# A change to a kernel

A Trainium2 kernel in raw Bass. Each change is traced through the code before it is run; then its result is given, and at the end why.

## The inputs

From the reference program:

~~~python
kernel_name = 'mk_xattn_ffn_d2_seqx_r4_b40b0f'
~~~

The reference program's inputs, by name, type and shape:

~~~text
x: float32 [2, 1024, 256]
ctx_1024: float32 [2, 77, 256]
mask_BxS2_bf1: bool [2, 77]
L0_xattn_Wq: float32 [256, 256]
L0_xattn_bq: float32 [256]
L0_xattn_Wk: float32 [256, 256]
L0_xattn_bk: float32 [256]
L0_xattn_Wv: float32 [256, 256]
L0_xattn_bv: float32 [256]
L0_xattn_Wo: float32 [256, 256]
L0_xattn_bo: float32 [256]
L0_xattn_rk_table: float32 [257, 16]
L0_xattn_rv_table: float32 [257, 16]
L0_ffn_router_weight: float32 [8, 256]
L0_ffn_router_bias: float32 [8]
L0_ffn_gate_up_proj: float32 [8, 256, 1024]
L0_ffn_gate_up_bias: float32 [8, 1024]
L0_ffn_down_proj: float32 [8, 512, 256]
L0_ffn_down_bias: float32 [8, 256]
L1_xattn_ln_x_g: float32 [256]
L1_xattn_ln_x_b: float32 [256]
L1_xattn_ln_l_g: float32 [256]
L1_xattn_ln_l_b: float32 [256]
L1_xattn_qn_g: float32 [64]
L1_xattn_kn_g: float32 [64]
L1_xattn_Wq: float32 [256, 1024]
L1_xattn_Wkv: float32 [256, 2048]
L1_xattn_Wout: float32 [1024, 256]
L1_xattn_bout: float32 [256]
L1_ffn_Wg: float32 [256, 8]
L1_ffn_W1: float32 [8, 256, 1024]
L1_ffn_b1: float32 [8, 1024]
L1_ffn_W2: float32 [8, 1024, 256]
L1_ffn_b2: float32 [8, 256]
~~~

## The kernel

This version passes the check below. Parts that the changes do not touch are left out, as marked.

~~~python
from contextlib import ExitStack, contextmanager
import concourse.bass as bass
from concourse import mybir
import numpy as np
F32 = mybir.dt.float32
F32R = mybir.dt.float32r
BF16 = mybir.dt.bfloat16
I32 = mybir.dt.int32
U32 = mybir.dt.uint32
U8 = mybir.dt.uint8
ALU = mybir.AluOpType
ACT = mybir.ActivationFunctionType
AX = mybir.AxisListType
P = 128
BATCH, SEQ, E = 2, 1024, 256
CTX = 77
TOKENS = BATCH * SEQ
TILES = TOKENS // P
EC = E // P
# ... lines 20 to 25 left out
LN_GROUP = 4
# ... lines 27 to 33 left out
BANK = 512
NE = 8
TOPK = 2
SLOT_COLS = TOPK * TILES
BLOCKS = (TOPK * TOKENS + NE * (P - 1)) // P
DUMP = TOPK * TOKENS
H1, D1 = 16, 64
KEYS = SEQ + CTX
KT_TILES = SEQ // P + 1
PAIRS = H1 // 2
# ... lines 44 to 48 left out
class Steps:
    def __init__(self, engine, sem):
        self.engine, self.sem, self.n = engine, sem, 0
    def mark(self, ins):
        self.n += 1
        return ins.then_inc(self.sem, 1)
    def after(self, ins):
        self.mark(ins)
        self.engine.wait_ge(self.sem, self.n)
def layer_norm(nc, name, src, dst, ident, dstT=None, gain=None, shift=None, store=None):
    with phase(nc) as ctx:
        sb = lambda n, s, d=F32: ctx.enter_context(nc.sbuf_tensor(f"{name}_{n}", s, d))
        sem = lambda n: nc.alloc_semaphore(f"{name}_{n}")
# ... lines 62 to 67 left out
        stats_done, moments_done, variance_done = sem("stats_done"), sem("moments_done"), sem("variance_done")
        exponent_set, rstd_done, dst_done = sem("exponent_set"), sem("rstd_done"), sem("dst_done")
        turned_done, copied = sem("turned_done"), sem("copied")
        block = ctx.enter_context(nc.Block())
        @block.vector
        def _(dve):
            def moments_of(g):
                tiles = range(g * LN_GROUP, (g + 1) * LN_GROUP)
                for t in tiles:
                    nc.vector.bn_stats(stats[:, t, :], src[:, t, :]).then_inc(stats_done, 1)
# ... lines 78 to 80 left out
                dve.wait_ge(moments_done, tiles.stop)
                cols = slice(tiles.start, tiles.stop)
                nc.vector.tensor_scalar(variance[:, cols], moments[:, cols, 1], LN_EPS, None, ALU.add).then_inc(variance_done, 1)
            moments_of(0)
            for g in range(TILES // LN_GROUP):
# ... lines 86 to 88 left out
                for t in range(g * LN_GROUP, (g + 1) * LN_GROUP):
                    nc.vector.tensor_scalar(dst[:, t, :], src[:, t, :], moments[:, t, 0:1], rstd[:, t:t + 1],
                                            ALU.subtract, ALU.mult).then_inc(dst_done, 1)
        @block.gpsimd
        def _(pool):
            nc.gpsimd.memset(exponent[:, :], -0.5).then_inc(exponent_set, 1)
            pool.wait_ge(exponent_set, 1)
            for g in range(TILES // LN_GROUP):
                pool.wait_ge(variance_done, g + 1)
                cols = slice(g * LN_GROUP, (g + 1) * LN_GROUP)
                nc.gpsimd.tensor_tensor(rstd[:, cols], variance[:, cols], exponent[:, cols], ALU.pow).then_inc(rstd_done, 1)
# ... lines 100 to 109 left out
        def _(act):
            for t in range(TILES if dstT is not None else 0):
                act.wait_ge(turned_done, t + 1)
                cols = slice(t * P, (t + 1) * P)
                if gain is None:
                    nc.scalar.activation(dstT[:, :, cols], turned[t % 4][:, :, :], ACT.Copy).then_inc(copied, 1)
# ... lines 116 to 127 left out
def load_residual(nc, x, ident_in, xres, ident):
    with phase(nc) as ctx:
# ... lines 130 to 132 left out
        def _(sp):
            sp.dma_start(xres[:, :, :], x.rearrange("b (t p) e -> p (b t) e", p=P)).then_inc(x_loaded, 16)
            sp.dma_start(ident[:, :], ident_in).then_inc(x_loaded, 16)
            sp.wait_ge(x_loaded, 32)
def layer0_attention(nc, I, xres, ident):
    with phase(nc) as ctx:
        sb = lambda n, s, d=F32: ctx.enter_context(nc.sbuf_tensor(f"a0_{n}", s, d))
        sem = lambda n: nc.alloc_semaphore(f"a0_{n}")
# ... lines 141 to 144 left out
        QT = sb("QT", [P, EC, TOKENS])
# ... lines 146 to 154 left out
        with ExitStack() as c2:
            sb2 = lambda n, s, d=F32: c2.enter_context(nc.sbuf_tensor(f"a0p_{n}", s, d))
# ... lines 157 to 169 left out
            with nc.Block() as block:
                @block.sync
                def _(sp):
# ... lines 173 to 177 left out
                    sp.dma_start(bv[:, :], I["L0_xattn_bv"].to_broadcast([CTX, E])).then_inc(loaded, 16)
                    sp.dma_start(rv0[:, :], I["rv_far"].to_broadcast([CTX, E])).then_inc(loaded, 16)
                    sp.dma_start(bo[:, :], I["L0_xattn_bo"].to_broadcast([P, E])).then_inc(loaded, 16)
# ... lines 181 to 188 left out
            step, bias_ready, tails = sem2("step"), sem2("bias_ready"), sem2("tails")
# ... lines 190 to 227 left out
            def _(act):
# ... lines 229 to 233 left out
                for g in range(EC):
                    for n in range(TOKENS // BANK):
                        i = g * (TOKENS // BANK) + n
                        act.wait_ge(q_done, i + 1)
                        nc.scalar.activation(QT[:, g, n * BANK:(n + 1) * BANK], pq[i % 4][:, :], ACT.Identity,
                                             bias=bqs[:, g:g + 1], scale=D0 ** -0.5).then_inc(q_out, 1)
            @block.vector
            def _(dve):
# ... lines 242 to 245 left out
                nc.vector.tensor_scalar(bqs[:, :], bq[:, :], D0 ** -0.5, None, ALU.mult).then_inc(bias_ready, 1)
# ... lines 247 to 270 left out
        GB = GROUP // 2
        SB = H0 // GB
# ... lines 273 to 289 left out
        ps = ctx.enter_context(nc.psum_tensor("a0_ps", [P, SB, BANK], F32))
        pt = [ctx.enter_context(nc.psum_tensor(f"a0_pt{i}", [P, TURN, P], F32)) for i in range(2)]
        po = ctx.enter_context(nc.psum_tensor("a0_po", [P, H0, V0], F32))
        py = ctx.enter_context(nc.psum_tensor("a0_py", [P, BANK], F32))
        d_done, d_out = sem("d_done"), sem("d_out")
        d_stored = [sem(f"d_stored{i}") for i in range(2)]
        d_back = [sem(f"d_back{n}") for n in range(NN)]
        p_back = [sem(f"p_back{n}") for n in range(NN)]
        s_done, s_shift, p_done = (sem(n) for n in ("s_done", "s_shift", "p_done"))
        p_stored, t_done, t_out, pt_used = (sem(n) for n in ("p_stored", "t_done", "t_out", "pt_used"))
        o_out, ot_done, ot_out, y_done, y_out = (sem(n) for n in ("o_out", "ot_done", "ot_out", "y_done", "y_out"))
        step = sem("step")
# ... lines 302 to 321 left out
        for h in range(H0):
            for c in range(h * CTX // P, ((h + 1) * CTX - 1) // P + 1):
                lo, hi = max(h * CTX, c * P), min((h + 1) * CTX, (c + 1) * P)
# ... lines 325 to 327 left out
        padded, v_placed = sem("padded"), sem("v_placed")
# ... lines 329 to 453 left out
        def _(act):
            for k in range(NN * DGROUPS):
# ... lines 456 to 460 left out
                nc.scalar.activation(dist[:, n % 2, :, h:h + DHEADS].rearrange("p j h -> p h j"),
                                     ps[:, k % SB, 0:DHEADS * BAND].rearrange("p (h j) -> p h j", h=DHEADS),
                                     ACT.Copy).then_inc(d_out, 1)
# ... lines 464 to 472 left out
            for n, (i, r, blocks) in enumerate(ROUNDS):
# ... lines 474 to 477 left out
                nc.scalar.activation(probT[0:rows, n % 2, 0:k, :], pt[n % 2][0:rows, 0:k, :], ACT.Copy).then_inc(t_out, 1)
                if r == 2:
                    if i:
# ... lines 481 to 483 left out
                        nc.scalar.activation(OT[:, :, :], py[:, 0:E].rearrange("p (c n) -> p c n", c=EC),
                                             ACT.Copy).then_inc(ot_out, 1)
# ... lines 486 to 490 left out
            nc.scalar.activation(OT[:, :, :], py[:, 0:E].rearrange("p (c n) -> p c n", c=EC), ACT.Copy).then_inc(ot_out, 1)
        @block.vector
        def _(dve):
            s = Steps(dve, step)
            nc.vector.memset(prob[:, :, H0 * CTX:], 0.0).then_inc(padded, 1)
            def shift(i):
                t = soft_order[i]
                dve.wait_ge(s_done, i + 1)
                src = ps[:, :, 0:GB * CTX].rearrange("p b (h k) -> p b h k", h=GB)
                if t in near_tiles:
# ... lines 501 to 506 left out
                    src = biased[:, :, :].rearrange("p (b h) k -> p b h k", b=SB)
# ... lines 508 to 510 left out
                nc.vector.tensor_tensor(
                    shifted[:, :, :].rearrange("p (b h) k -> p b h k", b=SB), src,
                    peak[:, i % 2, :].rearrange("p (b h) -> p b h", b=SB).unsqueeze(3).to_broadcast([P, SB, GB, CTX]),
                    ALU.subtract).then_inc(s_shift, 1)
            def normalise(i):
# ... lines 516 to 519 left out
                nc.vector.tensor_tensor(O[:, :, :], po[:, :, 0:D0],
                                        rsum[:, :].unsqueeze(2).to_broadcast([P, H0, D0]), ALU.mult).then_inc(o_out, 1)
# ... lines 522 to 537 left out
def route(nc, name, layer, xnT, lists, constants, constants_loaded, refill):
    with phase(nc) as ctx:
        sb = lambda n, s, d=F32: ctx.enter_context(nc.sbuf_tensor(f"{name}_{n}", s, d))
        sem = lambda n: nc.alloc_semaphore(f"{name}_{n}")
        Wr, br, iota, lane, before = constants
# ... lines 543 to 552 left out
        first = sb("first", [P, TILES])
# ... lines 554 to 562 left out
        part = sb("part", [P, 2, SLOT_COLS], I32)
# ... lines 564 to 578 left out
        step, shifted, exps = sem("step"), sem("shifted"), sem("exps")
        logits_done, masks_done, counts_done, hot_done, inverse_done = (
            sem(n) for n in ("logits_done", "masks_done", "counts_done", "hot_done", "inverse_done"))
# ... lines 582 to 608 left out
        def _(dve):
# ... lines 610 to 624 left out
            v.tensor_tensor(less[:, :, :], logits[:, :, :], top[:, :, 0:1].to_broadcast([P, TILES, NE]),
                            ALU.subtract).then_inc(shifted, 1)
            v.tensor_tensor(gap[:, :], top[:, :, 1], top[:, :, 0], ALU.subtract).then_inc(shifted, 1)
# ... lines 628 to 648 left out
            src, k = 0, 1
            while k < SLOT_COLS:
# ... lines 651 to 653 left out
                src, k = 1 - src, 2 * k
# ... lines 655 to 660 left out
            src, k = 0, 1
            while k < NE:
# ... lines 663 to 665 left out
                src, k = 1 - src, 2 * k
# ... lines 667 to 702 left out
def experts(nc, name, layer, ident, lists, xn_rows, y_rows, up, down, bup, bdown, weights_ready, ff):
    FC = ff // P
    UP = E * 4
    def reached(engine, sem, value):
        if not isinstance(value, int) or value > 0:
            engine.wait_ge(sem, value)
    with phase(nc) as ctx:
        sb = lambda n, s, d=F32: ctx.enter_context(nc.sbuf_tensor(f"{name}_{n}", s, d))
        sem = lambda n: nc.alloc_semaphore(f"{name}_{n}")
        ps = lambda n, s: ctx.enter_context(nc.psum_tensor(f"{name}_{n}", s, F32))
# ... lines 713 to 722 left out
        py = ps("py", [P, BANK])
        gathered = [sem(f"gathered{q}") for q in range(GATHERS)]
        scattered = sem("scattered")
        xT_done, xT_out, h_done, h_out, a_done, aT_done, aT_out, y_done, y_out = (
            sem(n) for n in ("xT_done", "xT_out", "h_done", "h_out", "a_done", "aT_done", "aT_out", "y_done", "y_out"))
        step, gate_ready, sig_ready = sem("step"), sem("gate_ready"), sem("sig_ready")
# ... lines 729 to 759 left out
        def _(pe):
# ... lines 761 to 766 left out
            def body(s, r):
# ... lines 768 to 771 left out
                if within(s):
# ... lines 773 to 775 left out
                    for half in range(UP // BANK):
                        for c in range(EC):
                            cols = slice(half * BANK, (half + 1) * BANK)
# ... lines 779 to 801 left out
        def _(act):
            def copy_x(b):
                act.wait_ge(xT_done, b + 1)
                reached(act, h_done, b)
                nc.scalar.activation(xT[:, :, :], pxT[:, 0:E].rearrange("p (c n) -> p c n", c=EC), ACT.Copy).then_inc(xT_out, 1)
            def body(s, r):
# ... lines 808 to 810 left out
                if within(s - 1):
                    act.wait_ge(aT_done, s)
                    reached(act, y_done, s - 2)
                    nc.scalar.activation(aT[:, 1 - q, :, :], paT[:, 0:FC, :], ACT.Copy).then_inc(aT_out, 1)
                if within(s + 1):
                    copy_x(s + 1)
                if within(s):
# ... lines 818 to 820 left out
                    else:
                        act.wait_ge(gate_ready, s + 1)
                        reached(act, a_done, s)
                        nc.scalar.activation(sig[:, :], h[:, q, 0:ff], ACT.Sigmoid, scale=1.702).then_inc(sig_ready, 1)
            steps(act, body)
        @block.vector
        def _(dve):
            v = nc.vector
            dve.wait_ge(weights_ready[0], weights_ready[1])
            def body(s, r):
                q = r % 2
                if within(s):
# ... lines 833 to 837 left out
                    if layer == 0:
# ... lines 839 to 843 left out
                        v.tensor_tensor(a[:, q, :], h[:, q, 0:ff], sig[:, :], ALU.mult).then_inc(step, 1)
                        dve.wait_ge(step, s * 2 + 2)
                        v.scalar_tensor_tensor(a[:, q, :], h[:, q, ff:], 1.0, a[:, q, :], ALU.add, ALU.mult).then_inc(a_done, 1)
# ... lines 847 to 853 left out
def combine(nc, name, gates, y_rows, xres, out=None):
    with phase(nc) as ctx:
        got = [ctx.enter_context(nc.sbuf_tensor(f"{name}_got{i}", [P, TOPK, E], F32)) for i in range(4)]
        loaded = [nc.alloc_semaphore(f"{name}_loaded{i}") for i in range(4)]
        added, half = nc.alloc_semaphore(f"{name}_added"), nc.alloc_semaphore(f"{name}_half")
# ... lines 859 to 868 left out
        def _(act):
            if out is not None:
                tiles = out.rearrange("b (t p) e -> (b t) p e", p=P)
                for t in range(TILES):
                    act.wait_ge(added, t + 1)
                    act.dma_start(tiles[t], xres[:, t, :]).then_inc(stored, 16)
                act.wait_ge(stored, 16 * TILES)
        @block.vector
        def _(dve):
            for t in range(TILES):
                dve.wait_ge(loaded[t % 4], 16 * (t // 4 + 1))
                nc.vector.scalar_tensor_tensor(xres[:, t, :], got[t % 4][:, 0, :], gates[:, 0, t:t + 1], xres[:, t, :],
                                               ALU.mult, ALU.add).then_inc(half, 1)
                dve.wait_ge(half, t + 1)
                nc.vector.scalar_tensor_tensor(xres[:, t, :], got[t % 4][:, 1, :], gates[:, 1, t:t + 1], xres[:, t, :],
                                               ALU.mult, ALU.add).then_inc(added, 1)
def mixture(nc, I, xres, ident, layer, out=None):
# ... lines 886 to 893 left out
    with phase(nc) as ctx:
        gates = ctx.enter_context(nc.sbuf_tensor(f"{name}_gates", [P, TOPK, TILES], F32))
        with ExitStack() as c2:
            sb = lambda n, s, d=F32: c2.enter_context(nc.sbuf_tensor(f"{name}_{n}", s, d))
            sem = lambda n: nc.alloc_semaphore(f"{name}_{n}")
            lists = {"gates": gates, "gather": sb("gather", [P, BLOCKS], U32), "scatter": sb("scatter", [P, BLOCKS], U32),
                     "expert": sb("expert", [P, BLOCKS], I32)}
            constants_loaded, weights_loaded, rows_stored = sem("constants_loaded"), sem("weights_loaded"), sem("rows_stored")
# ... lines 902 to 917 left out
            def refill(sp, logits_done, inverse_done):
# ... lines 919 to 923 left out
                sp.dma_start(bdown[:, :, :].rearrange("p e n -> p (e n)"),
                             I[wbdown].to_broadcast([P, NE * E])).then_inc(weights_loaded, 16)
# ... lines 926 to 929 left out
            with nc.Block() as block:
                @block.sync
                def _(sp):
                    for dst, src in constants:
                        sp.dma_start(dst, src).then_inc(constants_loaded, 16)
                    for e in range(NE):
                        sp.dma_start(up[:, e], I[wup][e].rearrange("(c p) n -> p c n", p=P)).then_inc(weights_loaded, 16)
                    sp.dma_start(bup[:, :, :].rearrange("p e n -> p (e n)"),
                                 I[wbup].to_broadcast([P, NE * E * 4])).then_inc(weights_loaded, 16)
                    load_down(sp, range(NE - 2 * lent))
            layer_norm(nc, f"{name}ln", xres, xn, ident, xnT, store=(xn_rows, rows_stored))
            route(nc, f"{name}r", layer, xnT, lists, (Wr, br, iota, lane, before), (constants_loaded, 16 * len(constants)), refill)
            c3.close()
            experts(nc, f"{name}e", layer, ident, lists, xn_rows, y_rows, up, down, bup, bdown,
                    (weights_loaded, 16 * (2 * NE + 2)), ff)
        combine(nc, f"{name}c", gates, y_rows, xres, out)
class Pair:
    def __init__(self, g, b, hp, parity):
        self.g, self.b, self.hp, self.parity = g, b, hp, parity
    def previous(self):
        if isinstance(self.g, int):
            return Pair(self.g - 1, *divmod(self.g - 1, PAIRS), 1 - self.parity) if self.g else None
        return Pair(self.g - 1, self.b, self.hp - 1, 1 - self.parity)
    def next(self):
        if isinstance(self.g, int):
            return Pair(self.g + 1, *divmod(self.g + 1, PAIRS), 1 - self.parity) if self.g + 1 < BATCH * PAIRS else None
        return Pair(self.g + 1, self.b, self.hp + 1, 1 - self.parity)
UNITS = 2 * (SEQ // P)
GROUPS = UNITS // 4
# ... lines 959 to 968 stand in the diff
    return (pair, u + by) if u + by < UNITS else (pair.next(), u + by - UNITS)
def group_before(pair, u, by):
    gi = u // 4 - by
    return (pair, gi) if gi >= 0 else (pair.previous(), gi + GROUPS)
def all_pairs(engine, body):
    for b in range(BATCH):
        first, last = b * PAIRS, (b + 1) * PAIRS - 1
        body(Pair(first, b, 0, 0))
        with engine.Fori(0, PAIRS // 2 - 1) as i:
            for r in (1, 2):
                body(Pair(i * 2 + (first + r), b, i * 2 + r, r % 2))
        body(Pair(last, b, PAIRS - 1, (PAIRS - 1) % 2))
def layer1_attention(nc, I, xres, ident):
    with phase(nc) as outer:
        OC = H1 * D1 // P
# ... lines 984 to 986 left out
        sb = lambda n, s, d=F32: attn.enter_context(nc.sbuf_tensor(f"a1_{n}", s, d))
        sem = lambda n: nc.alloc_semaphore(f"a1_{n}")
# ... lines 989 to 991 left out
        gamma = sb("gamma", [P, 1])
        maskf = sb("maskf", [P, BATCH, CTX])
        with ExitStack() as c2:
            sb2 = lambda n, s, d=F32: c2.enter_context(nc.sbuf_tensor(f"a1n_{n}", s, d))
# ... lines 996 to 1007 left out
            var, expo, rstd = sb2("var", [CTX, BATCH]), sb2("expo", [CTX, BATCH]), sb2("rstd", [CTX, BATCH])
# ... lines 1009 to 1012 left out
            with nc.Block() as block:
                @block.sync
                def _(sp):
                    for dst, src in ((lng, "ln_l_g"), (lnb, "ln_l_b"), (cng, "ln_x_g"), (cnb, "ln_x_b")):
                        sp.dma_start(dst[:, :], I[f"L1_xattn_{src}"]).then_inc(loaded, 16)
                    sp.dma_start(qg[:, :], I["L1_xattn_qn_g"]).then_inc(loaded, 16)
                    sp.dma_start(kg[:, :], I["L1_xattn_kn_g"]).then_inc(loaded, 16)
                    sp.dma_start(mask[:, :, :].rearrange("p b k -> p (b k)"),
                                 I["mask"].to_broadcast([P, BATCH * CTX])).then_inc(loaded, 16)
# ... lines 1022 to 1024 left out
                    sp.dma_start(bout[:, :], I["L1_xattn_bout"].to_broadcast([P, E])).then_inc(w_out_loaded, 16)
                    sp.wait_ge(loaded, 144)
                @block.gpsimd
                def _(pool):
# ... lines 1029 to 1031 left out
                    nc.gpsimd.tensor_tensor(rstd[:, :], var[:, :], expo[:, :], ALU.pow).then_inc(rstd_done, 1)
                @block.vector
                def _(dve):
# ... lines 1035 to 1045 left out
                    v.tensor_scalar(var[:, :], moments[:, :, 1], LN_EPS, None, ALU.add).then_inc(var_done, 1)
                    dve.wait_ge(rstd_done, 1)
                    for b in range(BATCH):
                        v.tensor_scalar(cn[:, b, :], c[:, b, :], moments[:, b, 0:1], rstd[:, b:b + 1],
                                        ALU.subtract, ALU.mult).then_inc(cn_done, 1)
# ... lines 1051 to 1066 left out
            with nc.Block() as block:
                @block.vector
                def _(dve):
# ... lines 1070 to 1072 left out
                    for e in range(EC):
                        x = ctxT[:, e, :].rearrange("p (b k) -> p b k", b=BATCH)
                        y = stand_in[:, e, :].rearrange("p (b k) -> p b k", b=BATCH)
                        first = latT[:, e, :].rearrange("p (b s) -> p b s", b=BATCH)[:, :, 0:1].to_broadcast([P, BATCH, CTX])
                        s.mark(v.tensor_tensor(x, x, maskf[:, :, :], ALU.mult))
                        s.after(v.tensor_tensor(y, first, maskn[:, :, :], ALU.mult))
                        s.after(v.tensor_tensor(x, x, y, ALU.add))
        W2 = KEYS + 1
        S = SEQ // P
        KHL = sb("KHL", [P, 2, 2, 2, W2], F32R)
        QHL = sb("QHL", [P, 2, 2, SEQ], F32R)
        V = sb("V", [P, 2, KT_TILES, 2, D1])
        W = sb("W", [P, 2, 3, EC, P])
        knat, qnat = sb("knat", [P, KT_TILES, P]), sb("qnat", [P, S, P])
        square = sb("square", [P, KT_TILES, P])
        kvar, qvar = sb("kvar", [P, KT_TILES * 2]), sb("qvar", [P, S * 2])
# ... lines 1089 to 1096 stand in the diff
        probT = sb("probT", [P, 2, KT_TILES, 2, 2 * P])
        part_peak = sb("part_peak", [P, 2, 2])
        latent_sum = sb("latent_sum", [P, 2])
        masked = sb("masked", [P, CTX])
        rsum = sb("rsum", [P, 2, 2, 2])
        rwide = sb("rwide", [P, 2, 2, D1])
        rT = sb("rT", [P, 2 * P])
        OT = sb("OT", [P, 2 * P])
        slot = [attn.enter_context(nc.psum_tensor(f"a1_slot{i}", [P, 3 * BANK], F32)) for i in range(2)]
        side = attn.enter_context(nc.psum_tensor("a1_side", [P, BANK], F32))
        po = attn.enter_context(nc.psum_tensor("a1_po", [P, BANK], F32))
        po_t = po[:, 0:2 * P]
        sums, py = slot[0][:, SEQ + P:SEQ + 3 * P], slot[1][:, SEQ + P:SEQ + P + E]
        filled, act_freed, dve_freed = sem("filled"), sem("act_freed"), sem("dve_freed")
        set_up, padded, squared, bounded, powered, scaled, summed = (
            sem(n) for n in ("set_up", "padded", "squared", "bounded", "powered", "scaled", "summed"))
        high, qhigh, qlow, bank_filled, part_peaked, peaked = (
            sem(n) for n in ("high", "qhigh", "qlow", "bank_filled", "part_peaked", "peaked"))
# ... lines 1115 to 1120 stand in the diff
        HALF = S // 2
        block = attn.enter_context(nc.Block())
        @block.sync
        def _(sp):
            def load_weights(hp, parity):
                sp.dma_start(W[:, parity].rearrange("p i c n -> p (i c n)"),
                             I["L1_xattn_Wpair"][bass.ds(hp, 1)].rearrange("a p i c n -> p (a i c n)")
# ... lines 1128 to 1137 stand in the diff
        @block.gpsimd
        def _(pool):
            g_ = nc.gpsimd
            g_.memset(expo[:, :], -0.5).then_inc(set_up, 1)
            g_.memset(one[:, :], 1.0).then_inc(set_up, 1)
            g_.memset(knat[:, KT_TILES - 1, :], 0.0).then_inc(set_up, 1)
# ... lines 1144 to 1151 stand in the diff
                    g_.tensor_tensor(sq, nat[:, :, :], nat[:, :, :], ALU.mult).then_inc(squared, 1)
                    pool.wait_ge(squared, n * 2 + (j + 1))
                    half, folds = sq.rearrange("p t (h d) -> p (t h) d", h=2), FOLDS
                    for k in range(folds):
                        w = D1 >> (k + 1)
                        g_.tensor_tensor(half[:, :, 0:w], half[:, :, 0:w], half[:, :, w:2 * w], ALU.add).then_inc(summed, 1)
                        if k + 1 < folds:
                            pool.wait_ge(summed, (n * 2 + j) * folds + (k + 1))
# ... lines 1160 to 1181 stand in the diff
                             ALU.add).then_inc(based, 1)
            body(Pair(1, 0, 0, 1), False)
            with pool.Fori(1, BATCH * PAIRS // 2) as i:
                for r in range(2):
                    body(Pair(i * 2 + r, 0, 0, r), False)
        @block.tensor
        def _(pe):
            t_ = nc.tensor
            def project(out, x, i, parity):
                for c in range(EC):
                    ins = t_.matmul(out, x[:, c, :], W[:, parity, i, c, :], start=c == 0, stop=c == EC - 1)
                return ins
            def piece(pair, step):
                k = PIECES.index(step)
                if k or not (isinstance(pair.g, int) and pair.g == 0):
                    before = PIECES[k - 1]
                    owner = pair if k else Pair(pair.g - 1, 0, 0, 0)
                    if before in COPIED:
                        pe.wait_ge(act_freed, count(owner, before, COPIED))
                    else:
                        pe.wait_ge(dve_freed, count(owner, before, SPLIT))
                if k == 0:
                    pe.wait_ge(w_loaded[pair.parity], (pair.g - pair.parity) * 8 + 16)
                b, par = pair.b, pair.parity
                ctx = ctxT[:, :, b * CTX:(b + 1) * CTX]
                lo = HALF if step.endswith("b") else 0
# ... lines 1208 to 1237 stand in the diff
                        ins = t_.matmul(out[:, lo:hi], q, KHL[:, pair.parity, h, part, lo:hi],
                                        start=part == 0, stop=part == 1)
                    ins.then_inc(bank_filled, 1)
            def turn(pair, u):
                out = slot[u % 2]
                t_.transpose(out[0:CTX, SEQ:SEQ + P], prob[:, u % 2, SEQ:KEYS], ident[:, :]).then_inc(turned, 1)
                for j in range(S):
                    ins = t_.transpose(out[:, j * P:(j + 1) * P], prob[:, u % 2, j * P:(j + 1) * P], ident[:, :])
                    if j % HALF == HALF - 1:
                        ins.then_inc(turned, 1)
            def weigh(pair, gi, part):
                if part == 0:
                    pe.wait_ge(probT_act, pair.g * UNITS + (gi + 1) * 4)
                    pe.wait_ge(probT_dve, pair.g * UNITS + (gi + 1) * 4)
                    if gi or not (isinstance(pair.g, int) and pair.g == 0):
                        pe.wait_ge(normalised, pair.g * GROUPS + gi)
                    if gi == 0:
                        pe.wait_ge(act_freed, count(pair, "Vb", COPIED))
                for j in PARTS[part]:
                    rows = P if j < S else CTX
                    for h in range(2):
                        ins = t_.matmul(po_t[h * D1:(h + 1) * D1, :], V[0:rows, pair.parity, j, h, :], probT[0:rows, gi % 2, j, h, :],
                                        start=j == PARTS[0][0], stop=j == PARTS[-1][-1])
                if part == len(PARTS) - 1:
                    ins.then_inc(weighed, 1)
            def turn_sums(pair, gi):
                pe.wait_ge(widened, pair.g * GROUPS + (gi + 1))
                for t in range(2):
                    ins = t_.transpose(sums[:, t * P:(t + 1) * P],
                                       rwide[:, t, :, :].rearrange("p h d -> p (h d)"), ident[:, :])
                ins.then_inc(r_turned, 1)
            def project_outputs(pair, gi, t):
                if t == 0:
                    pe.wait_ge(normalised, pair.g * GROUPS + (gi + 1))
                t_.matmul(py, OT[:, t * P:(t + 1) * P], Wout[:, bass.ds(pair.hp, 1), :].rearrange("p a n -> p (a n)"),
                          start=True, stop=True).then_inc(y_done, 1)
            start = Pair(0, 0, 0, 0)
            for step in PIECES:
                piece(start, step)
            pe.wait_ge(padded, 10)
            score(start, 0)
            score(start, 1)
            pe.wait_ge(w_out_loaded, 32)
            def body(pair):
# ... lines 1282 to 1289 stand in the diff
                    if u % 4 == 2 and one_before[0]:
                        turn_sums(*one_before)
                    turn(pair, u)
                    if one_before[0]:
                        weigh(*one_before, u % 4)
                    nxt = ahead(pair, u, 2)
                    if nxt[0]:
                        pe.wait_ge(probT_act, pair.g * UNITS + (u + 1))
                        pe.wait_ge(probT_dve, pair.g * UNITS + (u + 1))
                        score(*nxt)
            all_pairs(pe, body)
            last = Pair(BATCH * PAIRS - 1, BATCH - 1, PAIRS - 1, (PAIRS - 1) % 2)
            pe.wait_ge(probT_act, BATCH * PAIRS * UNITS)
            turn_sums(last, GROUPS - 1)
            project_outputs(last, GROUPS - 2, 0)
            for part in range(len(PARTS)):
                weigh(last, GROUPS - 1, part)
            for gi, t in ((GROUPS - 2, 1), (GROUPS - 1, 0), (GROUPS - 1, 1)):
                pe.wait_ge(added, BATCH * PAIRS * GROUPS * 2 - (GROUPS - gi) * 2 + t)
                project_outputs(last, gi, t)
        @block.scalar
        def _(act):
            a_ = nc.scalar
            def piece(pair, step):
                act.wait_ge(filled, count(pair, step, PIECES))
                first = isinstance(pair.g, int) and pair.g == 0
                lo = HALF if step.endswith("b") else 0
                half = side[:, :].rearrange("p (t h d) -> p t h d", h=2, d=D1)
# ... lines 1318 to 1333 stand in the diff
                    a_.activation(K[0:CTX, S], half[0:CTX, 0], ACT.Copy)
                    a_.activation(Vp[0:CTX, S], half[0:CTX, 1], ACT.Identity,
# ... lines 1336 to 1346 stand in the diff
                a_.activation(prob[:, u % 2, 0:SEQ], slot[u % 2][:, 0:SEQ], ACT.Exp, bias=bias, accum_out=latent_sum[:, u % 2:u % 2 + 1])
                a_.activation(prob[:, u % 2, SEQ:KEYS], slot[u % 2][:, SEQ:KEYS], ACT.Exp, bias=bias).then_inc(exped, 1)
            def copy_rest(pair, u):
                one_before, two_before = group_before(pair, u, 1), group_before(pair, u, 2)
                if u % 2 == 1 and two_before[0]:
                    act.wait_ge(added, (two_before[0].g * GROUPS + two_before[1]) * 2 + (u // 2 % 2 + 1))
                if u % 4 == 2 and one_before[0]:
                    act.wait_ge(r_out, one_before[0].g * GROUPS + (one_before[1] + 1))
                act.wait_ge(turned, (pair.g * UNITS + u) * 3 + 3)
                t, h = tile_head(u)
                a_.activation(probT[:, u // 4 % 2, HALF:KT_TILES, h, u % 2 * P:(u % 2 + 1) * P],
                              slot[u % 2][:, HALF * P:KT_TILES * P].rearrange("p (t q) -> p t q", q=P), ACT.Copy).then_inc(probT_act, 1)
            start = Pair(0, 0, 0, 0)
            for step in PIECES:
                piece(start, step)
            exponentials(start, 0)
# ... lines 1363 to 1370 stand in the diff
                        exponentials(*nxt)
            all_pairs(act, body)
        @block.vector
        def _(dve):
            v = nc.vector
            for p in range(2):
                for h in range(2):
                    for part in range(2):
                        v.memset(KHL[:, p, h, part, KEYS:W2].bitcast(F32), 0.0).then_inc(padded, 1)
            for i in range(2):
                v.memset(slot[i][:, 2 * BANK:], 0.0).then_inc(padded, 1)
            def peak(pair, u):
                n = (pair.g * UNITS + u) * 3
                part = part_peak[:, u % 2, :]
                for i, (lo, hi, banks) in enumerate(((0, BANK, 1), (BANK, KEYS, 3))):
                    dve.wait_ge(bank_filled, n + banks)
                    v.tensor_reduce(part[:, i:i + 1], slot[u % 2][:, lo:hi], AX.X, ALU.max).then_inc(part_peaked, 1)
# ... lines 1388 to 1406 stand in the diff
                    v.tensor_scalar(var[:, :], sums[:, :, 0], D1 * 1e-16, None, ALU.max).then_inc(bounded, 1)
            def copy_first(pair, u):
                dve.wait_ge(turned, (pair.g * UNITS + u) * 3 + 2)
                t, h = tile_head(u)
                v.tensor_copy(probT[:, u // 4 % 2, 0:HALF, h, u % 2 * P:(u % 2 + 1) * P],
                              slot[u % 2][:, 0:HALF * P].rearrange("p (t q) -> p t q", q=P)).then_inc(probT_dve, 1)
            def row_sum(pair, u):
                dve.wait_ge(exped, pair.g * UNITS + (u + 1))
                if u or not (isinstance(pair.g, int) and pair.g == 0):
                    dve.wait_ge(row_summed, pair.g * UNITS + u)
                t, h = tile_head(u)
                v.tensor_tensor_reduce(masked[:, :], prob[:, u % 2, SEQ:KEYS], maskf[:, pair.b, :], 1.0,
                                       latent_sum[:, u % 2:u % 2 + 1], ALU.mult, ALU.add,
                                       accum_out=rsum[:, u // 4 % 2, u % 2, h:h + 1]).then_inc(row_summed, 1)
            def invert(pair, gi):
# ... lines 1422 to 1425 left out
                v.tensor_copy(rwide[:, :, :, :], r.unsqueeze(3).to_broadcast([P, 2, 2, D1])).then_inc(widened, 1)
# ... lines 1427 to 1429 left out
            def normalise(pair, gi):
                dve.wait_ge(r_out, pair.g * GROUPS + (gi + 1))
                dve.wait_ge(weighed, pair.g * GROUPS + (gi + 1))
                v.tensor_tensor(OT[:, :], po_t, rT[:, :], ALU.mult).then_inc(normalised, 1)
            def add_outputs(pair, gi, t):
                dve.wait_ge(y_done, (pair.g * GROUPS + gi) * 2 + (t + 1))
                x = xres[:, pair.b * S + 2 * gi + t, :]
                v.tensor_tensor(x, x, py, ALU.add).then_inc(added, 1)
            start = Pair(0, 0, 0, 0)
            for step in PIECES:
                piece(start, step)
                bound(start, step)
            peak(start, 0)
            peak(start, 1)
            dve.wait_ge(based, 1)
            def body(pair):
                after = pair.next()
                for u in range(UNITS):
# ... lines 1448 to 1455 stand in the diff
                    if u % 4 == 2 and one_before[0]:
                        dve.wait_ge(turned, (pair.g * UNITS + u) * 3 + 1)
                        copy_sums(*one_before)
                    copy_first(pair, u)
                    row_sum(pair, u)
                    if u % 4 == 3:
                        invert(pair, u // 4)
# ... lines 1463 to 1470 stand in the diff
            dve.wait_ge(normalised, BATCH * PAIRS * GROUPS - 1)
            copy_sums(last, GROUPS - 1)
            for t in range(2):
                add_outputs(last, GROUPS - 2, t)
            normalise(last, GROUPS - 1)
            for t in range(2):
                add_outputs(last, GROUPS - 1, t)
            dve.wait_ge(added, BATCH * PAIRS * GROUPS * 2)
        attn.close()
def layer0_mixture(nc, I, xres, ident):
    mixture(nc, I, xres, ident, 0)
def layer1_mixture(nc, I, xres, ident, out=None):
    mixture(nc, I, xres, ident, 1, out)
PHASES = [layer0_attention, layer0_mixture, layer1_attention, layer1_mixture]
def lay_out(inputs):
    a = {n: np.asarray(v) for n, v in inputs.items()}
    out = {"x": a["x"], "ident": np.eye(P, dtype=np.float32)}
# ... lines 1488 to 1522 left out
def program(nc, I, out):
    with ExitStack() as ctx:
        xres = ctx.enter_context(nc.sbuf_tensor("xres", [P, TILES, E], F32))
        ident = ctx.enter_context(nc.sbuf_tensor("ident", [P, P], F32))
# ... lines 1527 to 1542 left out
~~~

## The check

Each version is built for the chip and then run in the instruction-level simulator with its race detector on. The run must end, and the outputs must be finite and agree with the reference within bounds. A version can fail by a data race, a semaphore race, a deadlock, NaN or inf, wrong values, a read of memory that it has not written, or a refusal by the build. The simulator fills memory that was never written with NaN and refuses most reads of bytes that still belong to an earlier tile.

## Change 1, to the kernel above

~~~diff
--- before.py
+++ after.py
@@ -959,10 +959,11 @@
 def tile_head(u):
     return u // 4 * 2 + u % 2, u // 2 % 2
 PARTS = [[8, 0], [1, 2], [3, 4], [5, 6, 7]]
-PIECES = ["Ka", "Kb", "c", "Qa", "Qb", "Va", "Vb", "K0a", "K0b", "K1a", "K1b", "Kc", "Q0a", "Q1a", "Q0b", "Q1b"]
-QUERY_TURNS = ["Q0a", "Q1a", "Q0b", "Q1b"]
-COPIED = ["Ka", "Kb", "c", "Qa", "Qb", "Va", "Vb"] + QUERY_TURNS
-SPLIT = [p for p in PIECES if p not in COPIED]
+PIECES = ["Ka", "Kb", "c", "Qa", "Qb", "Va", "Vb", "Kta", "Ktb", "Ktc", "Qta", "Qtb"]
+QUERY_TURNS = ["Qta", "Qtb"]
+SPLIT = ["Kta", "Ktb", "Ktc"]
+COPIED = [p for p in PIECES if p not in SPLIT]
+PIECE_OF = dict(enumerate(PIECES[:10] + [None] + QUERY_TURNS))
 def count(pair, step, steps):
     return pair.g * len(steps) + (steps.index(step) + 1)
 def ahead(pair, u, by):
@@ -1089,8 +1090,8 @@
         kinv, qinv = sb("kinv", [P, KT_TILES * 2]), sb("qinv", [P, S * 2])
         expo = sb("expo", [P, KT_TILES * 2])
         one = sb("one", [P, 1])
-        kdup = sb("kdup", [P, KT_TILES, 2, 2, D1])
-        qdup = sb("qdup", [P, S, 2, 2, D1])
+        KT = sb("KT", [P, 2, KEYS], F32R)
+        QT = sb("QT", [P, 2, SEQ], F32R)
         qgam = sb("qgam", [P, 2, BANK])
         npeak = sb("npeak", [P, 2])
         prob = sb("prob", [P, 2, KEYS])
@@ -1115,6 +1116,7 @@
         exped, turned, probT_act, probT_dve, row_summed, inverted, widened, r_turned, r_out = (
             sem(n) for n in ("exped", "turned", "probT_act", "probT_dve", "row_summed", "inverted", "widened", "r_turned", "r_out"))
         weighed, normalised, y_done, added, based = (sem(n) for n in ("weighed", "normalised", "y_done", "added", "based"))
+        k_spread, q_spread = sem("k_spread"), sem("q_spread")
         w_loaded = [sem(f"w_loaded{i}") for i in range(2)]
         NSET = 3
         FOLDS = D1.bit_length() - 1
@@ -1128,10 +1130,25 @@
                              ).then_inc(w_loaded[parity], 16)
             for i in range(2):
                 load_weights(i, i)
+            def spread_keys(pair):
+                sp.wait_ge(dve_freed, count(pair, "Ktc", SPLIT))
+                for h in range(2):
+                    for half in range(2):
+                        sp.dma_start(KHL[half * D1:(half + 1) * D1, pair.parity, h, :, 0:KEYS].bitcast(F32),
+                                     KT[h * D1:(h + 1) * D1, :, :].bitcast(F32)).then_inc(k_spread, 16)
+            def spread_queries(pair, k):
+                sp.wait_ge(qlow, pair.g * 2 + (k + 1))
+                for h in range(2):
+                    for part in range(2):
+                        sp.dma_start(QHL[part * D1:(part + 1) * D1, pair.parity, h, k * BANK:(k + 1) * BANK].bitcast(F32),
+                                     QT[h * D1:(h + 1) * D1, part, k * BANK:(k + 1) * BANK].bitcast(F32)).then_inc(q_spread, 16)
             def body(pair):
                 if not isinstance(pair.g, int) or pair.g + 2 < BATCH * PAIRS:
-                    sp.wait_ge(filled, count(pair, PIECES[-1], PIECES))
+                    sp.wait_ge(filled, count(pair, "Vb", PIECES))
                     load_weights((pair.hp + 2) % PAIRS if isinstance(pair.g, int) else pair.hp + 2, pair.parity)
+                spread_keys(pair)
+                for k in range(2):
+                    spread_queries(pair, k)
             all_pairs(sp, body)
             sp.wait_ge(w_loaded[0], 16 * (BATCH * PAIRS // 2 + 1))
             sp.wait_ge(w_loaded[1], 16 * (BATCH * PAIRS // 2))
@@ -1144,8 +1161,7 @@
             pool.wait_ge(set_up, NSET)
             def body(pair, first):
                 n = pair.g
-                for j, (nat, dup, var, inv, step, last) in enumerate(((knat, kdup, kvar, kinv, "c", "Kc"),
-                                                                      (qnat, qdup, qvar, qinv, "Qb", "Q1b"))):
+                for j, (nat, var, inv, step) in enumerate(((knat, kvar, kinv, "c"), (qnat, qvar, qinv, "Qb"))):
                     tiles = nat.shape[1]
                     pool.wait_ge(act_freed, count(pair, step, COPIED))
                     sq = square[:, 0:tiles, :]
@@ -1160,22 +1176,16 @@
                     pool.wait_ge(bounded, n * 2 + (j + 1))
                     g_.tensor_tensor(inv[:, :], var[:, :], expo[:, 0:2 * tiles], ALU.pow).then_inc(powered, 1)
                     pool.wait_ge(powered, n * 2 + (j + 1))
-                    if not first:
-                        pool.wait_ge(filled, count(Pair(pair.g - 1, 0, 0, 0), last, PIECES))
-                    for h in range(2):
-                        src = nat[:, :, h * D1:(h + 1) * D1]
-                        scale = inv[:, :].rearrange("p (t h) -> p t h", h=2)[:, :, h:h + 1].to_broadcast([P, tiles, D1])
-                        for d in range(2):
-                            ins = g_.tensor_tensor(dup[:, :, h, d, :], src, scale, ALU.mult)
-                    ins.then_inc(scaled, 1)
+                    x = nat[:, :, :].rearrange("p t (h d) -> p (t h) d", h=2)
+                    g_.tensor_tensor(x, x, inv[:, :].unsqueeze(2).to_broadcast([P, 2 * tiles, D1]), ALU.mult).then_inc(scaled, 1)
+                if not first:
+                    pool.wait_ge(q_spread, n * 128)
                 for k, step in enumerate(QUERY_TURNS):
-                    lo = BANK if step.endswith("b") else 0
+                    cols = slice(k * BANK, (k + 1) * BANK)
                     pool.wait_ge(act_freed, count(pair, step, COPIED))
-                    q = QHL[:, pair.parity, int(step[1]), lo:lo + BANK]
-                    g_.tensor_tensor(q, qgam[:, k % 2, :], one[:, :].to_broadcast([P, BANK]), ALU.mult).then_inc(qhigh, 1)
-                    pool.wait_ge(qhigh, n * 4 + (k + 1))
-                    g_.tensor_tensor(q[D1:, :], qgam[D1:, k % 2, :], q[D1:, :], ALU.subtract).then_inc(qlow, 1)
-                    pool.wait_ge(qlow, n * 4 + (k + 1))
+                    g_.tensor_tensor(QT[:, 0, cols], qgam[:, k, :], one[:, :].to_broadcast([P, BANK]), ALU.mult).then_inc(qhigh, 1)
+                    pool.wait_ge(qhigh, n * 2 + (k + 1))
+                    g_.tensor_tensor(QT[:, 1, cols], qgam[:, k, :], QT[:, 0, cols], ALU.subtract).then_inc(qlow, 1)
             body(Pair(0, 0, 0, 0), True)
             pool.wait_ge(w_out_loaded, 32)
             g_.tensor_tensor(xres[:, :, :], xres[:, :, :], bout[:, :].unsqueeze(1).to_broadcast([P, TILES, E]),
@@ -1208,30 +1218,26 @@
                 if step == "c":
                     project(side[0:CTX, 0:P], ctx, 1, par)
                     ins = project(side[0:CTX, P:2 * P], ctx, 2, par)
-                elif len(step) == 2 and step != "Kc":
+                elif len(step) == 2:
                     for j in range(HALF):
                         t = b * S + lo + j
                         ins = project(side[:, j * P:(j + 1) * P], latT[:, :, t * P:(t + 1) * P], "QKV".index(step[0]), par)
                 else:
                     pe.wait_ge(scaled, pair.g * 2 + (1 if step[0] == "K" else 2))
-                    dup = kdup if step[0] == "K" else qdup
-                    if step == "Kc":
-                        for h in range(2):
-                            ins = t_.transpose(side[:, h * CTX:(h + 1) * CTX], dup[0:CTX, S, h, :, :].rearrange("p a d -> p (a d)"),
-                                               ident[0:CTX, 0:CTX])
+                    nat = knat if step[0] == "K" else qnat
+                    if step == "Ktc":
+                        ins = t_.transpose(side[:, 0:CTX], nat[0:CTX, S, :], ident[0:CTX, 0:CTX])
                     else:
-                        h = int(step[1])
                         for j in range(HALF):
-                            ins = t_.transpose(side[:, j * P:(j + 1) * P], dup[:, lo + j, h, :, :].rearrange("p a d -> p (a d)"),
-                                               ident[:, :])
+                            ins = t_.transpose(side[:, j * P:(j + 1) * P], nat[:, lo + j, :], ident[:, :])
                 ins.then_inc(filled, 1)
             def score(pair, u):
                 out = slot[u % 2]
                 t, h = tile_head(u)
                 if u == 0:
-                    pe.wait_ge(dve_freed, count(pair, "Kc", SPLIT))
-                if u % 2 == 0 and t % HALF == 0:
-                    pe.wait_ge(qlow, count(pair, QUERY_TURNS[h + t // HALF * 2], QUERY_TURNS))
+                    pe.wait_ge(k_spread, (pair.g + 1) * 64)
+                if u % (UNITS // 2) == 0:
+                    pe.wait_ge(q_spread, pair.g * 128 + (u // (UNITS // 2) + 1) * 64)
                 q = QHL[:, pair.parity, h, t * P:(t + 1) * P]
                 for lo, hi in ((0, BANK), (BANK, SEQ), (SEQ, W2)):
                     for part in range(2):
@@ -1282,8 +1288,8 @@
                 after = pair.next()
                 for u in range(UNITS):
                     one_before, two_before = group_before(pair, u, 1), group_before(pair, u, 2)
-                    if after:
-                        piece(after, PIECES[u])
+                    if after and PIECE_OF.get(u):
+                        piece(after, PIECE_OF[u])
                     pe.wait_ge(exped, pair.g * UNITS + (u + 1))
                     if u % 2 == 1 and two_before[0]:
                         project_outputs(*two_before, u // 2 % 2)
@@ -1318,16 +1324,13 @@
                 Vp = V[:, pair.parity]
                 K = knat[:, :, :].rearrange("p t (h d) -> p t h d", h=2)
                 Q = qnat[:, :, :].rearrange("p t (h d) -> p t h d", h=2)
-                if step in ("Ka", "Qa"):
-                    if first:
-                        act.wait_ge(set_up, NSET)
-                    else:
-                        act.wait_ge(scaled, pair.g * 2 - (1 if step == "Ka" else 0))
+                if step == "Ka" and first:
+                    act.wait_ge(set_up, NSET)
                 if step in QUERY_TURNS:
                     k = QUERY_TURNS.index(step)
-                    if k >= 2 or not first:
-                        act.wait_ge(qlow, count(pair, step, QUERY_TURNS) - 2)
-                    a_.activation(qgam[:, k % 2, :], side[:, :], ACT.Copy, scale=gamma[:, 0:1]).then_inc(act_freed, 1)
+                    if not first:
+                        act.wait_ge(qlow, pair.g * 2 - (1 - k))
+                    a_.activation(qgam[:, k, :], side[:, :], ACT.Copy, scale=gamma[:, 0:1]).then_inc(act_freed, 1)
                 elif step in ("Ka", "Kb", "Qa", "Qb"):
                     a_.activation((K if step[0] == "K" else Q)[:, lo:lo + HALF], half, ACT.Copy).then_inc(act_freed, 1)
                 elif step == "c":
@@ -1336,11 +1339,12 @@
                                   scale=valid[:, pair.b:pair.b + 1]).then_inc(act_freed, 1)
                 elif step[0] == "V":
                     a_.activation(Vp[:, lo:lo + HALF], half, ACT.Copy).then_inc(act_freed, 1)
-                elif step == "Kc":
-                    a_.activation(KHL[:, pair.parity, :, 0, SEQ:KEYS], side[:, 0:2 * CTX].rearrange("p (h k) -> p h k", h=2),
-                                  ACT.Copy).then_inc(high, 1)
                 else:
-                    a_.activation(KHL[:, pair.parity, int(step[1]), 0, lo * P:lo * P + BANK], side[:, :], ACT.Copy).then_inc(high, 1)
+                    if step == "Kta" and not first:
+                        act.wait_ge(k_spread, pair.g * 64)
+                    lo = {"Kta": 0, "Ktb": BANK, "Ktc": SEQ}[step]
+                    hi = min(lo + BANK, KEYS)
+                    a_.activation(KT[:, 0, lo:hi], side[:, 0:hi - lo], ACT.Copy).then_inc(high, 1)
             def exponentials(pair, u):
                 act.wait_ge(peaked, pair.g * UNITS + (u + 1))
                 bias = npeak[:, u % 2:u % 2 + 1]
@@ -1363,8 +1367,8 @@
             def body(pair):
                 after = pair.next()
                 for u in range(UNITS):
-                    if after:
-                        piece(after, PIECES[u])
+                    if after and PIECE_OF.get(u):
+                        piece(after, PIECE_OF[u])
                     copy_rest(pair, u)
                     nxt = ahead(pair, u, 1)
                     if nxt[0]:
@@ -1388,19 +1392,14 @@
                 dve.wait_ge(part_peaked, (pair.g * UNITS + u) * 2 + 2)
                 v.tensor_reduce(npeak[:, u % 2:u % 2 + 1], part, AX.X, ALU.max, negate=True).then_inc(peaked, 1)
             def piece(pair, step):
-                lo = HALF if step.endswith("b") else 0
                 if step in SPLIT:
                     dve.wait_ge(high, count(pair, step, SPLIT))
-                    if step == "Kc":
-                        K, src = KHL[:, pair.parity, :, :, SEQ:KEYS], side[:, 0:2 * CTX].rearrange("p (h k) -> p h k", h=2)
-                        ins = v.tensor_tensor(K[:, :, 1], src, K[:, :, 0], ALU.subtract)
-                    else:
-                        K = KHL[:, pair.parity, int(step[1]), :, lo * P:lo * P + BANK]
-                        ins = v.tensor_tensor(K[:, 1], side[:, :], K[:, 0], ALU.subtract)
-                    ins.then_inc(dve_freed, 1)
+                    lo = {"Kta": 0, "Ktb": BANK, "Ktc": SEQ}[step]
+                    hi = min(lo + BANK, KEYS)
+                    v.tensor_tensor(KT[:, 1, lo:hi], side[:, 0:hi - lo], KT[:, 0, lo:hi], ALU.subtract).then_inc(dve_freed, 1)
             def bound(pair, step):
-                if step in ("Qb", "K0b"):
-                    j = int(step == "K0b")
+                if step in ("Qb", "Ktb"):
+                    j = int(step == "Ktb")
                     var = (kvar, qvar)[j]
                     dve.wait_ge(summed, pair.g * (2 * FOLDS) + (j + 1) * FOLDS)
                     sums = square[:, 0:(KT_TILES, S)[j], :].rearrange("p t (h d) -> p (t h) d", h=2)
@@ -1448,8 +1447,8 @@
                     one_before, two_before = group_before(pair, u, 1), group_before(pair, u, 2)
                     if u % 4 == 0 and two_before[0]:
                         normalise(*two_before)
-                    if after:
-                        piece(after, PIECES[u])
+                    if after and PIECE_OF.get(u):
+                        piece(after, PIECE_OF[u])
                     if u % 2 == 1 and two_before[0]:
                         dve.wait_ge(turned, (pair.g * UNITS + u) * 3 + 1)
                         add_outputs(*two_before, u // 2 % 2)
@@ -1463,8 +1462,8 @@
                     nxt = ahead(pair, u, 2)
                     if nxt[0]:
                         peak(*nxt)
-                    if after:
-                        bound(after, PIECES[u])
+                    if after and PIECE_OF.get(u):
+                        bound(after, PIECE_OF[u])
             all_pairs(dve, body)
             last = Pair(BATCH * PAIRS - 1, BATCH - 1, PAIRS - 1, (PAIRS - 1) % 2)
             normalise(last, GROUPS - 2)
~~~

### Trace

1. Hunks, in order.
- PIECES drops to 12. SPLIT is Kta, Ktb, Ktc. COPIED is the other 9. PIECE_OF maps u to a piece, with none at u = 10.
- kdup and qdup go. KT [P,2,KEYS] and QT [P,2,SEQ], both F32R, arrive.
- Semaphores k_spread and q_spread arrive.
- SP copies KT to KHL and QT to QHL by DMA, and refills W after "Vb".
- Pool scales knat and qnat in place and writes QT instead of QHL. qhigh and qlow now count 2 per pair.
- PE transposes nat directly. score waits on k_spread and q_spread.
- ACT loses the `scaled` wait, writes qgam[k] and KT[:, 0].
- DVE writes KT[:, 1], and the q bound moves to "Ktb".
- The three bodies take PIECE_OF.

2. Space. kdup took 9·2·2·64·4 = 9216 bytes and qdup 8192, together 17408. KT takes 2·1101·4 = 8808 and QT 8192, together 17000. The total falls.

3. Does the layout still give the right product? The transpose of `nat[:, lo + j, :]` puts (h d) on partitions, so head h lies at h·64. KHL halves 0 and 1 both receive KT rows h·64.. with both parts, and QHL half `part` receives QT part `part`. The two matmuls then sum (qh+ql)·Kh and (qh+ql)·Kl, as before. Both DMA sides keep partitions in dim 0 with 64 rows. Shapes are [64,2,1101] and [64,512] on each side, and both sides are viewed as F32, so there is no cast. Column KEYS of KHL still comes from the DVE memsets under `padded`.

4. Can ACT overwrite knat too early now that the `scaled` wait is gone? Ka of pair g waits `filled` for Ka of g. PE issues that after the transposes Kta..Ktc of g-1, and the matmul queue completes in program order. Those transposes waited for `scaled`, which follows Pool's squares and scaling. The same chain serves qnat, whose last readers are Qta and Qtb. For g = 0, `set_up` is waited at Ka.

5. KT reuse. ACT at Kta of g waits `k_spread, pair.g * 64`. The keys DMAs for g are issued only after `dve_freed` reaches Ktc of g, which follows that ACT wait. Thus at g = 1 only the first four DMAs can supply 64. The PE wait (g+1)·64 is likewise clean, because the next group's DMAs need ACT's wait at that same value first. DVE's write of KT[:, 1] follows `high`, itself after the ACT wait. This semaphore closes.

6. QT and qgam reuse. Pool waits `q_spread, n * 128` before writing pair n. All eight DMAs of every earlier pair have then ended, and none for n can exist, since qlow for n comes later. For qgam, k=0 waits qlow ≥ 2g-1 and k=1 waits 2g, the previous reads of each half. The in-place subtraction reads QT high after qhigh ≥ 2n+k+1.

7. KHL and QHL by parity. Spreads for g follow pieces that PE runs in body g-1, after the last scores of g-2. `filled` carries that through ACT to DVE or Pool and on to SP. W refill after "Vb" is also sound, since Kta.. and Qta.. no longer read W.

8. Do the engines go round without deadlock? In the prologue, PE Kta needs scaled 1, which needs bounded 1 from DVE at "Qb", reached before "Kta". Qta needs scaled 2, from bounded 2 at "Ktb"; DVE gets there after its Kta and Ktb splits, which need only scaled 1. SP passes filled Vb, dve_freed 3, then qlow 1 and 2. In the body, u = 0..9 give Ka..Ktc, u = 11 and 12 give Qta and Qtb, and score of the next pair begins at u = 14. No cycle appears. For g = 15 there is no next pair; SP still spreads 15 because its pieces ran in body 14.

9. What exactly meets PE's first q_spread wait? With g = 0 and u = 0, it is `pe.wait_ge(q_spread, pair.g * 128 + (u // (UNITS // 2) + 1) * 64)`, that is 64. The u = 8 wait is 128, and tile_head(8) gives t = 4, the second BANK. SP issues four DMAs for k = 0 after qlow ≥ 1, 16 each, 64 in all. It then executes `sp.wait_ge(qlow, pair.g * 2 + (k + 1))` with value 2 and issues four more on the same semaphore.

10. Does anything hold the k = 1 DMAs until the k = 0 ones have landed or PE has passed 64? qlow = 2 comes from Pool after its second subtraction, which waits `act_freed` for Qtb and qhigh 2. Qtb's ACT copy waits `filled`; PE's Qtb waits act_freed of Qta. None of these reads q_spread. Pool's own q_spread wait, n·128, is before both k. SP itself never waits on q_spread. So eight DMAs may be in flight, all adding to one semaphore.

11. The Trainium skill's DMA page says a DMA's 16 comes from engines finishing separately, and that two DMAs in flight sharing a semaphore can let a wait pass before the earlier one has fully landed. Same queue order is no completion order. With, say, 60 units from k = 0 and 4 early ones from k = 1, PE passes 64 and reads QHL columns 0:512 while some rows are still in flight. For pair g in the loop it repeats: spreads for k = 0 and 1 are released at u = 11 and 12, the wait for g·128+64 stands at u = 14. The wait of 128 at u = 8 is a full total and sound, as next-pair DMAs need Pool's n·128 wait first.

12. Weighing. Layout, space, buffer reuse, key spreading and progress all close. The q_spread threshold at the halfway value can be met by different increments, present structurally from pair 0 on every schedule, and only k = 0 data is wanted there. A data race on QHL is its consequence, but the ambiguous wait is met first. The forecast is a semaphore race on q_spread at 64.

Verdict before the run: it fails with a semaphore race (chance of passing: 7 in 100).

### Result

The version failed with a semaphore race.

~~~text
SemaphoreRace: PE (I-6067) waits for semaphore $141 a1_q_spread >= 64, which can be met by SP (I-5460) (incremented it to 16), SP (I-5461) (incremented it to 32), SP (I-5462) (incremented it to 48), SP (I-5463) (incremented it to 64) and also by SP (I-5465) (incremented it to 80), SP (I-5466) (incremented it to 96), SP (I-5467) (incremented it to 112), SP (I-5468) (incremented it to 128): on hardware the wait may pass after either.
~~~

## Trying a fix

Steps 9 to 11 found this. PE's wait `a1_q_spread >= 64` is the `u == 0` wait of `score`: I-5460 to I-5463 raise the count to 64, and I-5465 to I-5468 take it on to 128. Each half needs its own semaphore, which also keeps both halves in flight.

~~~diff
--- before.py
+++ after.py
@@ -1117,5 +1117,5 @@
             sem(n) for n in ("exped", "turned", "probT_act", "probT_dve", "row_summed", "inverted", "widened", "r_turned", "r_out"))
         weighed, normalised, y_done, added, based = (sem(n) for n in ("weighed", "normalised", "y_done", "added", "based"))
-        k_spread, q_spread = sem("k_spread"), sem("q_spread")
+        k_spread, q_spread = sem("k_spread"), [sem(f"q_spread{k}") for k in range(2)]
         w_loaded = [sem(f"w_loaded{i}") for i in range(2)]
         NSET = 3
@@ -1142,5 +1142,5 @@
                     for part in range(2):
                         sp.dma_start(QHL[part * D1:(part + 1) * D1, pair.parity, h, k * BANK:(k + 1) * BANK].bitcast(F32),
-                                     QT[h * D1:(h + 1) * D1, part, k * BANK:(k + 1) * BANK].bitcast(F32)).then_inc(q_spread, 16)
+                                     QT[h * D1:(h + 1) * D1, part, k * BANK:(k + 1) * BANK].bitcast(F32)).then_inc(q_spread[k], 16)
             def body(pair):
                 if not isinstance(pair.g, int) or pair.g + 2 < BATCH * PAIRS:
@@ -1179,7 +1179,7 @@
                     x = nat[:, :, :].rearrange("p t (h d) -> p (t h) d", h=2)
                     g_.tensor_tensor(x, x, inv[:, :].unsqueeze(2).to_broadcast([P, 2 * tiles, D1]), ALU.mult).then_inc(scaled, 1)
-                if not first:
-                    pool.wait_ge(q_spread, n * 128)
                 for k, step in enumerate(QUERY_TURNS):
+                    if not first:
+                        pool.wait_ge(q_spread[k], n * 64)
                     cols = slice(k * BANK, (k + 1) * BANK)
                     pool.wait_ge(act_freed, count(pair, step, COPIED))
@@ -1238,5 +1238,5 @@
                     pe.wait_ge(k_spread, (pair.g + 1) * 64)
                 if u % (UNITS // 2) == 0:
-                    pe.wait_ge(q_spread, pair.g * 128 + (u // (UNITS // 2) + 1) * 64)
+                    pe.wait_ge(q_spread[u // (UNITS // 2)], (pair.g + 1) * 64)
                 q = QHL[:, pair.parity, h, t * P:(t + 1) * P]
                 for lo, hi in ((0, BANK), (BANK, SEQ), (SEQ, W2)):
~~~

Each semaphore gains 64 per pair from four DMAs. PE waits for (g+1)·64, and the next DMAs on that semaphore follow Pool's wait for the same total, so they come after the counted increments. Each Pool wait guards just the QT columns that its half's DMAs read. One more semaphore is allocated, and no memory. The remaining risk is a second fault hidden behind the first, in `k_spread`, the spread data or left-out lines; the printed orders close. Chance of passing: 88 in 100.

The patched version passed the check.

The run confirms that a semaphore for each half closes the reported race and that no further fault shows in the check; the patched version was not run on a chip. The patch cures the fault. It adds no wait between the halves, so all eight query DMAs may still be in flight, and it keeps the whole change at the cost of one more semaphore. `k_spread` needs no mending: its waits are for full totals, and the next pair's key DMAs follow ACT's wait for the same total.

## Why change 1 failed

A wait at a partial total of DMA increments is sound only if the increments it does not count come after the wait, or after the increments that it counts. The Trainium skill's DMA page gives the reason: a DMA's engines finish separately, so a later DMA on the same semaphore can fill the count before an earlier one has landed.

A chip could be harmed too: PE could read QHL columns 0:512 still in flight (not run). Before the change Pool wrote QHL itself and PE waited on `qlow`.

The trace in hindsight. The forecast was right, and steps 9 to 11 decided it. One detail of step 6 is false: the subtraction is not in place, since it reads `QT[:, 0, cols]` and writes `QT[:, 1, cols]`; the forecast did not rest on it. In step 7 the words "no longer" are wrong: the transposing pieces did not read W before the change either, since they read kdup and qdup; the refill after "Vb" is sound all the same. The patched version supports step 5 on `k_spread`, whose lines it keeps, and steps 2 to 4 and 8 on space, layout, nat reuse and progress, though no run tested any of them alone. Pool's `n * 128` wait in step 6 was sound as a full total, but it counts only earlier pairs, so it could not order the two halves of one pair. The deciding steps rest on printed lines.

To carry over. When a change splits a DMA transfer into groups that add to one semaphore, check every wait at a partial total: the later group's increments must come after that wait or after the earlier group has landed; otherwise wait for the full total or give each group its own semaphore.
